# A change to a kernel

A Trainium2 kernel in Tile for eight cores. Each change is traced through the code before it is run; then its result is given, and at the end why.

## The inputs

The reference program's inputs, by name, type and shape, before any split over the cores:

~~~text
x: bfloat16 [128, 128, 256]
adj: bfloat16 [128, 128, 128]
L0_gnn_w_se: bfloat16 [3, 256]
L0_gnn_b_se: bfloat16 [3]
L0_gnn_conv1_w: bfloat16 [256, 256, 1]
L0_gnn_bn1_g: bfloat16 [256]
L0_gnn_bn1_b: bfloat16 [256]
L0_gnn_bn1_m: bfloat16 [256]
L0_gnn_bn1_v: bfloat16 [256]
L0_gnn_conv2_w: bfloat16 [256, 256, 17]
L0_gnn_bn2_g: bfloat16 [256]
L0_gnn_bn2_b: bfloat16 [256]
L0_gnn_bn2_m: bfloat16 [256]
L0_gnn_bn2_v: bfloat16 [256]
L0_gnn_w_msg: bfloat16 [256, 256]
L0_gnn_b_msg: bfloat16 [256]
L0_gnn_w_ih: bfloat16 [768, 512]
L0_gnn_b_ih: bfloat16 [768]
L0_gnn_w_hh: bfloat16 [768, 256]
L0_gnn_b_hh: bfloat16 [768]
L1_gnn_W1: bfloat16 [5, 256, 512]
L1_gnn_b1: bfloat16 [5, 512]
L1_gnn_W2: bfloat16 [5, 512, 256]
L1_gnn_b2: bfloat16 [5, 256]
L1_gnn_fusion_w: bfloat16 [5]
~~~

## The kernel

This version passes the check below.

~~~python
import numpy as np
import ml_dtypes
import concourse.bass as bass
import concourse.tile as tile
from concourse import mybir
BF = mybir.dt.bfloat16
F32 = mybir.dt.float32
ALU = mybir.AluOpType
ACT = mybir.ActivationFunctionType
AX = mybir.AxisListType
RG = [list(range(8))]
EPS = 1e-5
GROUPS = [list(range(25)), list(range(9)), [0, 9, 10, 11, 12, 13, 14],
          [6, 7, 8, 12, 13, 14], [3, 4, 5, 9, 10, 11]]
GN = [25, 9, 7, 6, 6]
GOFF = [0, 100, 136, 164, 188, 212]
NC_ = 212
def input_shard_spec():
    ax = ("core_a", "core_b", "hbm")
    return {"x": (ax, None, None), "adj": (ax, None, None)}
def _tables():
    t = {}
    t["ident"] = np.eye(128)
    sel = np.zeros((128, NC_))
    for g, idx in enumerate(GROUPS):
        for j in range(4):
            for i, n in enumerate(idx):
                sel[32 * j + n, GOFF[g] + j * GN[g] + i] = 1
    t["sel"] = sel
    pm = np.zeros((128, 5, 32))
    for g, idx in enumerate(GROUPS):
        for j in range(4):
            for n in idx:
                pm[32 * j + n, g, idx] = 1
    t["pmask"] = pm.reshape(128, 160)
    t["eye32"] = np.tile(np.eye(32), (4, 1))
    bm = np.zeros((128, 4))
    for j in range(4):
        bm[32 * j:32 * j + 32, j] = 1
    t["bmask"] = bm
    g1 = np.zeros((128, 112))
    gid = np.array([g for g in range(1, 5) for _ in range(4 * GN[g])])
    g1[:112] = (gid[:, None] == gid[None, :])
    for g in range(1, 5):
        g1[111 + g] = gid == g
    t["g1"] = g1
    ind = np.zeros((128, 5))
    ind[np.arange(112), gid] = 1
    t["ind"] = ind
    sc0 = np.zeros((128, 128))
    sc0[:100] = sel[:, :100].T
    sc1 = np.zeros((128, 128))
    sc1[:112] = sel[:, 100:].T
    t["scat0"] = sc0
    t["scat1"] = sc1
    t["ones"] = np.ones((128, 128))
    off, o = {}, 0
    for k, v in t.items():
        off[k] = (o, v.shape[1])
        o += v.shape[1]
    return np.concatenate(list(t.values()), 1).astype(ml_dtypes.bfloat16), off
def kernel(tc, ins, outs):
    nc = tc.nc
    x, adj, out = ins["x"], ins["adj"], outs[0]
    MM, TR = nc.tensor.matmul, nc.tensor.transpose
    tab_np, toff = _tables()
    tab_d = nc.inline_tensor(tab_np, name="consttab")
    import contextlib
    st = contextlib.ExitStack()
    with st:
        P = st.enter_context(tc.sbuf_pool(name="persist", bufs=1))
        pp = st.enter_context(tc.psum_pool(name="pp", bufs=6))
        tp = st.enter_context(tc.psum_pool(name="tp", bufs=2))
        tab = P.tile([128, tab_np.shape[1]], BF, name="tab")
        nc.scalar.dma_start(out=tab[:, 0:128], in_=tab_d[:, 0:128])
        def T(k):
            o, w = toff[k]
            return tab[:, o:o + w]
        ident = T("ident")
        xt = P.tile([128, 4, 4, 256], BF, name="xt")
        xr = x.rearrange("(g j) n d -> j n g d", j=4)
        for c in range(4):
            for j in range(4):
                nc.sync.dma_start(out=xt[32 * j:32 * j + 32, c, :, :], in_=xr[j, 32 * c:32 * c + 32])
        vec = P.tile([64, 128], BF, name="vec")
        nc.vector.memset(vec[:], 0.0)
        vro = {}
        r = 0
        for nm, pat in (("L0_gnn_bn1_g", 2), ("L0_gnn_bn1_b", 2), ("L0_gnn_bn1_m", 2), ("L0_gnn_bn1_v", 2),
                        ("L0_gnn_bn2_g", 2), ("L0_gnn_bn2_b", 2), ("L0_gnn_bn2_m", 2), ("L0_gnn_bn2_v", 2),
                        ("L0_gnn_b_ih", 6), ("L0_gnn_b_hh", 6)):
            nc.gpsimd.dma_start(out=vec[r:r + pat, :], in_=ins[nm].rearrange("(a p) -> a p", p=128))
            vro[nm] = r
            r += pat
        nc.gpsimd.dma_start(out=vec[r:r + 6, :], in_=ins["L0_gnn_w_se"].rearrange("s (k p) -> (s k) p", p=128))
        vro["w_se"] = r
        r += 6
        nc.gpsimd.dma_start(out=vec[r:r + 20, :], in_=ins["L1_gnn_b1"].rearrange("g (m p) -> (g m) p", p=128))
        vro["b1"] = r
        r += 20
        msgb = P.tile([1, 2, 256], BF, name="msgb")
        for i in range(2):
            nc.gpsimd.dma_start(out=msgb[:, i, :], in_=ins["L0_gnn_b_msg"].rearrange("(o d) -> o d", o=1))
        bse = P.tile([128, 3], BF, name="bse")
        nc.gpsimd.dma_start(out=bse[:], in_=ins["L0_gnn_b_se"].rearrange("(o d) -> o d", o=1).broadcast_to([128, 3]))
        fw = P.tile([128, 5], BF, name="fw")
        nc.gpsimd.dma_start(out=fw[:], in_=ins["L1_gnn_fusion_w"].rearrange("(o d) -> o d", o=1).broadcast_to([128, 5]))
        nc.scalar.dma_start(out=tab[:, 128:], in_=tab_d[:, 128:])
        nat_cm = tc.sbuf_pool(name="nat", bufs=1)
        N = nat_cm.__enter__()
        wmsg_n = N.tile([128, 2, 256], BF, name="wmsg_n")
        nc.scalar.dma_start(out=wmsg_n[:], in_=ins["L0_gnn_w_msg"].rearrange("(a p) i -> p a i", p=128))
        c1_n = N.tile([128, 2, 256], BF, name="c1_n")
        nc.scalar.dma_start(out=c1_n[:], in_=ins["L0_gnn_conv1_w"].rearrange("(a p) i k -> p a (i k)", p=128))
        c2_n = N.tile([128, 2, 256, 17], BF, name="c2_n")
        for a in range(2):
            nc.scalar.dma_start(out=c2_n[:, a], in_=ins["L0_gnn_conv2_w"][128 * a:128 * a + 128])
        adj_n = N.tile([128, 16, 128], BF, name="adj_n")
        nc.sync.dma_start(out=adj_n[:], in_=adj.rearrange("b n m -> n b m"))
        whh_n = N.tile([128, 6, 256], BF, name="whh_n")
        nc.sync.dma_start(out=whh_n[:], in_=ins["L0_gnn_w_hh"].rearrange("(a p) i -> p a i", p=128))
        wih_n = N.tile([128, 6, 512], BF, name="wih_n")
        nc.sync.dma_start(out=wih_n[:], in_=ins["L0_gnn_w_ih"].rearrange("(a p) i -> p a i", p=128))
        adjP = P.tile([128, 4, 32], BF, name="adjP")
        ar = adj.rearrange("(g j) n m -> j n g m", j=4)
        for j in range(4):
            nc.gpsimd.dma_start(out=adjP[32 * j:32 * j + 32], in_=ar[j, 0:32, :, 0:32])
        w1 = P.tile([128, 5, 2, 512], BF, name="w1")
        nc.sync.dma_start(out=w1[:], in_=ins["L1_gnn_W1"].rearrange("g (k p) e -> p g k e", p=128))
        w2 = P.tile([128, 5, 4, 256], BF, name="w2")
        nc.sync.dma_start(out=w2[:], in_=ins["L1_gnn_W2"].rearrange("g (k p) e -> p g k e", p=128))
        mhalf = P.tile([128, 20], F32, name="mhalf")
        nc.gpsimd.memset(mhalf[:], -0.5)
        def rsqrt_eps(dst, var, n, shape_tmp):
            t = P.tile([128, n], F32, name=shape_tmp)
            nc.gpsimd.tensor_scalar(out=t[:], in0=var, scalar1=EPS, scalar2=None, op0=ALU.add)
            nc.gpsimd.tensor_tensor(out=dst, in0=t[:], in1=mhalf[:, 0:n], op=ALU.pow)
        hT = P.tile([128, 2, 16, 128], BF, name="hT")
        st6 = P.tile([128, 16, 6], F32, name="st6")
        mv = P.tile([128, 16, 2], F32, name="mv")
        rstd = P.tile([128, 16], F32, name="rstd")
        xn = N.tile([128, 4, 4, 256], BF, name="xn")
        for c in range(4):
            for g in range(4):
                nc.vector.bn_stats(out=st6[:, 4 * c + g, :], in_=xt[:, c, g, :])
            for g in range(4):
                nc.vector.bn_aggr(out=mv[:, 4 * c + g, :], in_=st6[:, 4 * c + g, :])
            rsqrt_eps(rstd[:, 4 * c:4 * c + 4], mv[:, 4 * c:4 * c + 4, 1], 4, f"rt{c}")
            for g in range(4):
                i = 4 * c + g
                nc.vector.tensor_scalar(out=xn[:, c, g, :], in0=xt[:, c, g, :], scalar1=mv[:, i, 0:1],
                                        scalar2=rstd[:, i:i + 1], op0=ALU.subtract, op1=ALU.mult)
            ps = tp.tile([128, 2, 4, 128], BF, name="tps", tag="tp")
            for k in range(2):
                for g in range(4):
                    TR(ps[:, k, g, :], xn[:, c, g, 128 * k:128 * k + 128], ident)
            nc.scalar.activation(out=hT[:, :, :, 32 * c:32 * c + 32],
                                 in_=ps[:].rearrange("p k g (j n) -> p k (g j) n", n=32), func=ACT.Relu)
        ps = tp.tile([128, 64], BF, name="vps", tag="tp")
        TR(ps[:], vec[:], ident[0:64, 0:64])
        vT = P.tile([128, 64], F32, name="vT")
        nc.vector.tensor_copy(vT[:], ps[:])
        wse = P.tile([128, 3, 2], BF, name="wse")
        nc.vector.tensor_copy(wse[:], vT[:, vro["w_se"]:vro["w_se"] + 6].rearrange("p (s k) -> p s k", k=2))
        bnv = P.tile([128, 4], F32, name="bnv")
        bni = P.tile([128, 4], F32, name="bni")
        for i, nm in enumerate(("L0_gnn_bn1_v", "L0_gnn_bn2_v")):
            nc.vector.tensor_copy(bnv[:, 2 * i:2 * i + 2], vT[:, vro[nm]:vro[nm] + 2])
        rsqrt_eps(bni[:], bnv[:], 4, "bnt")
        bsc = P.tile([128, 4], F32, name="bsc")
        bbi = P.tile([128, 4], F32, name="bbi")
        for i, q in enumerate(("L0_gnn_bn1_", "L0_gnn_bn2_")):
            s = slice(2 * i, 2 * i + 2)
            vv = lambda nm: vT[:, vro[q + nm]:vro[q + nm] + 2]
            nc.vector.tensor_mul(bsc[:, s], bni[:, s], vv("g"))
            nc.vector.tensor_mul(bbi[:, s], bsc[:, s], vv("m"))
            nc.vector.tensor_sub(bbi[:, s], vv("b"), bbi[:, s])
        brz = P.tile([128, 4], F32, name="brz")
        nc.vector.tensor_add(brz[:], vT[:, vro["L0_gnn_b_ih"]:vro["L0_gnn_b_ih"] + 4],
                             vT[:, vro["L0_gnn_b_hh"]:vro["L0_gnn_b_hh"] + 4])
        bin_ = vT[:, vro["L0_gnn_b_ih"] + 4:vro["L0_gnn_b_ih"] + 6]
        bhn = vT[:, vro["L0_gnn_b_hh"] + 4:vro["L0_gnn_b_hh"] + 6]
        b1T = vT[:, vro["b1"]:vro["b1"] + 20]
        flip = [0]
        def evac(dst, src):
            flip[0] ^= 1
            if flip[0]:
                nc.vector.tensor_copy(dst, src)
            else:
                nc.scalar.copy(dst, src)
        def wtrans(nat, na, nk, name):
            w = P.tile([128, nk, na * 128], BF, name=name)
            per = 8 // na if na <= 4 else 1
            for k0 in range(0, nk, per):
                kk = min(per, nk - k0)
                ps = tp.tile([128, kk, na * 128], BF, name="wps", tag="tp")
                for k in range(kk):
                    for a in range(na):
                        TR(ps[:, k, 128 * a:128 * a + 128], nat[:, a, 128 * (k0 + k):128 * (k0 + k) + 128], ident)
                evac(w[:, k0:k0 + kk, :], ps[:])
            return w
        c1T = wtrans(c1_n, 2, 2, "c1T")
        wmT = wtrans(wmsg_n, 2, 2, "wmT")
        c1p = P.tile([128, 2, 16, 144], BF, name="c1p")
        nc.gpsimd.memset(c1p[:, :, :, 0:8], 0.0)
        nc.gpsimd.memset(c1p[:, :, :, 136:144], 0.0)
        for m in range(2):
            for q in range(4):
                ps = pp.tile([128, 4, 128], F32, name="c1ps", tag="pp")
                for k in range(2):
                    MM(ps[:], c1T[:, k, 128 * m:128 * m + 128], hT[:, k, 4 * q:4 * q + 4, :], start=k == 0, stop=k == 1)
                nc.scalar.activation(out=c1p[:, m, 4 * q:4 * q + 4, 8:136], in_=ps[:], func=ACT.Relu,
                                     bias=bbi[:, m:m + 1], scale=bsc[:, m:m + 1])
        msg = P.tile([128, 16, 256], BF, name="msg")
        sps = tp.tile([128, 16, 3], F32, name="sps", tag="tp")
        ones = T("ones")
        for q in range(8):
            ps = pp.tile([128, 2, 256], F32, name="mps", tag="pp")
            MM(ps[:], ones[0:1, :], msgb[:], start=True, stop=False)
            for i in range(2):
                b = 2 * q + i
                for k in range(2):
                    MM(ps[:, i, :], hT[:, k, b, :], wmT[:, k, :], start=False, stop=(i == 1 and k == 1))
            nc.scalar.activation(out=msg[:, 2 * q:2 * q + 2, :], in_=ps[:], func=ACT.Relu)
        for b in range(16):
            for k in range(2):
                MM(sps[:, b, :], hT[:, k, b, :], wse[:, :, k], start=k == 0, stop=k == 1)
        sf = P.tile([128, 16, 3], F32, name="sf")
        nc.vector.tensor_tensor(out=sf[:], in0=sps[:], in1=bse[:].unsqueeze(1).broadcast_to([128, 16, 3]), op=ALU.add)
        AL = N.tile([128, 16, 32], BF, name="AL")
        AR = N.tile([128, 16, 32], BF, name="AR")
        nc.gpsimd.memset(AL[:], 0.0)
        nc.gpsimd.memset(AR[:], 0.0)
        nc.gpsimd.memset(AL[:, :, 5:7], -1.0)
        nc.gpsimd.memset(AR[:, :, 3:5], 1.0)
        nc.vector.tensor_copy(AR[:, :, 0:3], sf[:])
        nc.vector.tensor_scalar_mul(AL[:, :, 0:3], AR[:, :, 0:3], 2.0)
        s2 = P.tile([128, 16, 3], F32, name="s2")
        nc.vector.tensor_mul(s2[:], AR[:, :, 0:3], AR[:, :, 0:3])
        sq = P.tile([128, 16], F32, name="sq")
        nc.vector.reduce_sum(out=sq[:], in_=s2[:], axis=AX.X)
        sqh = AR[:, :, 5]
        nc.vector.tensor_copy(sqh, sq[:])
        sql = P.tile([128, 16], F32, name="sql")
        nc.vector.tensor_sub(sql[:], sq[:], sqh)
        nc.vector.tensor_copy(AR[:, :, 6], sql[:])
        nc.vector.tensor_scalar_mul(AL[:, :, 3:5], AR[:, :, 5:7], -1.0)
        ALT = N.tile([128, 4, 128], BF, name="ALT")
        ART = N.tile([128, 4, 128], BF, name="ART")
        ps = tp.tile([128, 2, 4, 128], BF, name="aps", tag="tp")
        for s, src in enumerate((AL, AR)):
            for g in range(4):
                TR(ps[:, s, g, :], src[:, 4 * g:4 * g + 4, :], ident)
        nc.vector.tensor_copy(ALT[:], ps[:, 0])
        nc.vector.tensor_copy(ART[:], ps[:, 1])
        E = N.tile([128, 4, 4, 128], BF, name="E")
        for j in range(4):
            ps = pp.tile([128, 4, 128], F32, name="eps", tag="pp")
            sl = slice(32 * j, 32 * j + 32)
            for g in range(4):
                MM(ps[:, g, :], ALT[sl, g, :], ART[sl, g, :], start=True, stop=True, tile_position=(32 * j, 0))
            nc.scalar.activation(out=E[:, :, j, :], in_=ps[:], func=ACT.Exp)
        At = P.tile([128, 16, 128], BF, name="At")
        for hf in range(2):
            ps = tp.tile([128, 8, 128], BF, name="adps", tag="tp")
            for b in range(8):
                TR(ps[:, b, :], adj_n[:, 8 * hf + b, :], ident)
            nc.vector.tensor_mul(At[:, 8 * hf:8 * hf + 8, :],
                                 E[:, 2 * hf:2 * hf + 2].rearrange("p g j n -> p (g j) n"), ps[:])
        nmpT = P.tile([128, 2, 16, 128], BF, name="nmpT")
        for k in range(2):
            for q in range(4):
                ps = pp.tile([128, 4, 128], F32, name="nps", tag="pp")
                for i in range(4):
                    b = 4 * q + i
                    MM(ps[:, i, :], msg[:, b, 128 * k:128 * k + 128], At[:, b, :], start=True, stop=True)
                evac(nmpT[:, k, 4 * q:4 * q + 4, :], ps[:])
        c2T = P.tile([128, 2, 17, 256], BF, name="c2T")
        for k in range(2):
            for t0 in range(0, 17, 4):
                tn = min(4, 17 - t0)
                ps = tp.tile([128, tn, 256], BF, name="c2ps", tag="tp")
                for t in range(tn):
                    for a in range(2):
                        TR(ps[:, t, 128 * a:128 * a + 128], c2_n[:, a, 128 * k:128 * k + 128, t0 + t], ident)
                evac(c2T[:, k, t0:t0 + tn, :], ps[:])
        wihT = wtrans(wih_n, 6, 4, "wihT")
        whhT = wtrans(whh_n, 6, 2, "whhT")
        adjE = N.tile([128, 4, 32], BF, name="adjE")
        nc.vector.tensor_tensor(out=adjE[:], in0=adjP[:], in1=T("eye32").unsqueeze(1).broadcast_to([128, 4, 32]), op=ALU.add)
        t5 = N.tile([128, 5, 4, 32], BF, name="t5")
        nc.vector.tensor_tensor(out=t5[:], in0=adjE[:].unsqueeze(1).broadcast_to([128, 5, 4, 32]),
                                in1=T("pmask").rearrange("p (a m) -> p a m", m=32).unsqueeze(2).broadcast_to([128, 5, 4, 32]),
                                op=ALU.mult)
        deg = N.tile([128, 20], F32, name="deg")
        nc.vector.reduce_sum(out=deg[:], in_=t5[:].rearrange("p a g m -> p (a g) m"), axis=AX.X)
        dz = N.tile([128, 20], F32, name="dz")
        nc.vector.tensor_scalar(out=dz[:], in0=deg[:], scalar1=0.0, scalar2=None, op0=ALU.is_equal)
        nc.vector.tensor_add(deg[:], deg[:], dz[:])
        dinv = N.tile([128, 20], F32, name="dinv")
        nc.gpsimd.tensor_tensor(out=dinv[:], in0=deg[:], in1=mhalf[:], op=ALU.pow)
        nc.vector.tensor_scalar(out=dz[:], in0=dz[:], scalar1=-1.0, scalar2=1.0, op0=ALU.mult, op1=ALU.add)
        nc.vector.tensor_mul(dinv[:], dinv[:], dz[:])
        Bn = N.tile([128, 20, 32], BF, name="Bn")
        nc.vector.tensor_tensor(out=Bn[:], in0=t5[:].rearrange("p a g m -> p (a g) m"),
                                in1=dinv[:].unsqueeze(2).broadcast_to([128, 20, 32]), op=ALU.mult)
        BD = N.tile([128, 20, 4, 32], BF, name="BD")
        for j in range(4):
            nc.vector.tensor_scalar(out=BD[:, :, j, :], in0=Bn[:], scalar1=T("bmask")[:, j:j + 1], scalar2=None, op0=ALU.mult)
        P1 = P.tile([128, 4, NC_], BF, name="P1")
        P2a = P.tile([128, 4, 100], BF, name="P2a")
        P2b = P.tile([128, 4, 112], BF, name="P2b")
        o_ones, o_g1 = toff["ones"][0], toff["g1"][0]
        for g in range(4):
            nc.sync.dma_start(out=P2a[100:101, g, :], in_=tab_d[0:1, o_ones:o_ones + 100])
            nc.sync.dma_start(out=P2b[112:116, g, :], in_=tab_d[112:116, o_g1:o_g1 + 112])
        sel = T("sel")
        dv3 = dinv[:].rearrange("p (a g) -> p a g", g=4)
        for hf in range(2):
            ps = pp.tile([128, 2, 256], F32, name="p1ps", tag="pp")
            for i in range(2):
                for a in range(5):
                    MM(ps[:, i, GOFF[a]:GOFF[a + 1]], BD[:, 4 * a + 2 * hf + i, :, :], sel[:, GOFF[a]:GOFF[a + 1]],
                       start=True, stop=True)
            for a in range(5):
                w_ = GOFF[a + 1] - GOFF[a]
                nc.vector.tensor_tensor(out=P1[:, 2 * hf:2 * hf + 2, GOFF[a]:GOFF[a + 1]], in0=ps[:, :, GOFF[a]:GOFF[a + 1]],
                                        in1=dv3[:, a, 2 * hf:2 * hf + 2].unsqueeze(2).broadcast_to([128, 2, w_]), op=ALU.mult)
        ps = pp.tile([128, 4, 128], F32, name="p2ps", tag="pp")
        for g in range(4):
            MM(ps[0:100, g, 0:100], sel[:, 0:100], P1[:, g, 0:100], start=True, stop=True)
        nc.vector.tensor_copy(P2a[0:100], ps[0:100, :, 0:100])
        ps = pp.tile([128, 4, 128], F32, name="p3ps", tag="pp")
        for g in range(4):
            MM(ps[0:112, g, 0:112], sel[:, 100:212], P1[:, g, 100:212], start=True, stop=True)
        nc.vector.tensor_tensor(out=P2b[0:112], in0=ps[0:112, :, 0:112],
                                in1=T("g1")[0:112].unsqueeze(1).broadcast_to([112, 4, 112]), op=ALU.mult)
        fmx = P.tile([128, 1], F32, name="fmx")
        nc.vector.reduce_max(out=fmx[:], in_=fw[:], axis=AX.X)
        nfm = P.tile([128, 1], F32, name="nfm")
        nc.vector.tensor_scalar_mul(nfm[:], fmx[:], -1.0)
        fe = P.tile([128, 5], F32, name="fe")
        nc.scalar.activation(out=fe[:], in_=fw[:], func=ACT.Exp, bias=nfm[:, 0:1])
        fs = P.tile([128, 1], F32, name="fs")
        nc.vector.reduce_sum(out=fs[:], in_=fe[:], axis=AX.X)
        fr = P.tile([128, 1], F32, name="fr")
        nc.vector.reciprocal(fr[:], fs[:])
        nc.vector.tensor_scalar(out=fe[:], in0=fe[:], scalar1=fr[:, 0:1], scalar2=None, op0=ALU.mult)
        fi = P.tile([128, 5], F32, name="fi")
        nc.vector.tensor_mul(fi[:], fe[:], T("ind"))
        nw1 = P.tile([128, 1], F32, name="nw1")
        nc.vector.reduce_sum(out=nw1[:], in_=fi[:], axis=AX.X)
        nw0 = fe[:, 0:1]
        nat_cm.__exit__(None, None, None)
        xcT = P.tile([128, 2, 16, 128], BF, name="xcT")
        W = st.enter_context(tc.sbuf_pool(name="work", bufs=2, reuse_waits="tile"))
        for m in range(2):
            pss = [pp.tile([128, 4, 128], F32, name=f"cps{q}", tag="pp") for q in range(4)]
            for k in range(2):
                for t in range(17):
                    for q in range(4):
                        MM(pss[q][:], c2T[:, k, t, 128 * m:128 * m + 128], c1p[:, k, 4 * q:4 * q + 4, t:t + 128],
                           start=(k == 0 and t == 0), stop=(k == 1 and t == 16))
            for q in range(4):
                tmp = W.tile([128, 4, 128], F32, name="ctmp")
                nc.vector.scalar_tensor_tensor(out=tmp[:], in0=pss[q][:], scalar=bsc[:, 2 + m:3 + m],
                                               in1=hT[:, m, 4 * q:4 * q + 4, :], op0=ALU.mult, op1=ALU.add)
                nc.scalar.activation(out=xcT[:, m, 4 * q:4 * q + 4, :], in_=tmp[:], func=ACT.Relu,
                                     bias=bbi[:, 2 + m:3 + m])
        R = st.enter_context(tc.sbuf_pool(name="recv", bufs=2, reuse_waits="tile"))
        def gather_out(fin, c):
            every = R.tile([128, 8, 4, 256], BF, name="every")
            with tc.collective(replica_groups=RG, shared_outs=[every[:]], sems=1) as cc:
                (recv,) = cc.sems
                cc.remote_dma_broadcast_einops(every[:], fin[:], remote_sem=recv, repeat="R p g d -> S p R g d")
                cc.wait_inc(recv, 16, acquire=[every[:]])
            orr = out.rearrange("(r g j) n d -> j n r g d", j=4, g=4)
            for j in range(4):
                eng = nc.sync if j % 2 else nc.scalar
                eng.dma_start(out=orr[j, 32 * c:32 * c + 32].rearrange("n r g d -> n (r g) d"),
                              in_=every[32 * j:32 * j + 32].rearrange("n r g d -> n (r g) d"))
        x1f = P.tile([128, 4, 256], F32, name="x1f")
        def gru(c):
            ns = slice(32 * c, 32 * c + 32)
            oT = W.tile([128, 2, 16, 32], BF, name="oT")
            rhs = [xcT[:, 0, :, ns], xcT[:, 1, :, ns], nmpT[:, 0, :, ns], nmpT[:, 1, :, ns]]
            hh = [hT[:, 0, :, ns], hT[:, 1, :, ns]]
            for m in range(2):
                def gate(off, ih, wh):
                    ps = pp.tile([128, 16, 32], F32, name="gps", tag="pp")
                    o = off + 128 * m
                    ops = []
                    if wh:
                        ops += [(whhT[:, k, o:o + 128], hh[k]) for k in range(2)]
                    if ih:
                        ops += [(wihT[:, k, o:o + 128], rhs[k]) for k in range(4)]
                    for i, (l, r_) in enumerate(ops):
                        MM(ps[:], l, r_, start=i == 0, stop=i == len(ops) - 1)
                    return ps
                pr = gate(0, True, True)
                pn = gate(512, False, True)
                pi = gate(512, True, False)
                pz = gate(256, True, True)
                rr = W.tile([128, 16, 32], BF, name="rr")
                nc.scalar.activation(out=rr[:], in_=pr[:], func=ACT.Sigmoid, bias=brz[:, m:m + 1])
                zz = W.tile([128, 16, 32], BF, name="zz")
                nc.scalar.activation(out=zz[:], in_=pz[:], func=ACT.Sigmoid, bias=brz[:, 2 + m:3 + m])
                t1 = W.tile([128, 16, 32], F32, name="t1")
                nc.vector.scalar_tensor_tensor(out=t1[:], in0=pn[:], scalar=bhn[:, m:m + 1], in1=rr[:],
                                               op0=ALU.add, op1=ALU.mult)
                t2 = W.tile([128, 16, 32], F32, name="t2")
                nc.vector.tensor_add(t2[:], pi[:], t1[:])
                nn = W.tile([128, 16, 32], BF, name="nn")
                nc.scalar.activation(out=nn[:], in_=t2[:], func=ACT.Tanh, bias=bin_[:, m:m + 1])
                dd = W.tile([128, 16, 32], BF, name="dd")
                nc.vector.tensor_sub(dd[:], hh[m], nn[:])
                nc.vector.tensor_mul(dd[:], dd[:], zz[:])
                nc.vector.tensor_add(oT[:, m], dd[:], nn[:])
            fin = x1f if c == 0 else W.tile([128, 4, 256], BF, name="fin")
            ps = tp.tile([128, 4, 256], BF, name="ops", tag="tp")
            for g in range(4):
                for m in range(2):
                    TR(ps[:, g, 128 * m:128 * m + 128], oT[:, m, 4 * g:4 * g + 4, :], ident)
            nc.vector.tensor_add(fin[:], ps[:], xt[:, c])
            if c:
                gather_out(fin, c)
        gru(0)
        def l1():
            s6 = W.tile([128, 4, 6], F32, name="s6")
            m2 = W.tile([128, 4, 2], F32, name="m2")
            rs = W.tile([128, 4], F32, name="rs")
            for g in range(4):
                nc.vector.bn_stats(out=s6[:, g, :], in_=x1f[:, g, :])
                nc.vector.bn_aggr(out=m2[:, g, :], in_=s6[:, g, :])
            rsqrt_eps(rs[:], m2[:, :, 1], 4, "rtl1")
            nm = W.tile([128, 4], F32, name="nm")
            nc.vector.scalar_tensor_tensor(out=nm[:], in0=m2[:, :, 0], scalar=-1.0, in1=rs[:], op0=ALU.mult, op1=ALU.mult)
            h2 = P.tile([128, 4, 256], BF, name="h2")
            for g in range(4):
                nc.scalar.activation(out=h2[:, g, :], in_=x1f[:, g, :], func=ACT.Relu, bias=nm[:, g:g + 1],
                                     scale=rs[:, g:g + 1])
            hm = P.tile([128, 2, 4, NC_], BF, name="hm")
            for k in range(2):
                for hf in range(2):
                    ps = pp.tile([128, 2, NC_], F32, name="hmps", tag="pp")
                    for i in range(2):
                        g = 2 * hf + i
                        MM(ps[:, i, :], h2[:, g, 128 * k:128 * k + 128], P1[:, g, :], start=True, stop=True)
                    evac(hm[:, k, 2 * hf:2 * hf + 2, :], ps[:])
            H1 = P.tile([128, 4, 4, NC_], BF, name="H1")
            for a in range(5):
                w_ = GOFF[a + 1] - GOFF[a]
                cs = slice(GOFF[a], GOFF[a + 1])
                for em in range(4):
                    ps = pp.tile([128, 4, w_], F32, name="h1ps", tag="pp")
                    for k in range(2):
                        MM(ps[:], w1[:, a, k, 128 * em:128 * em + 128], hm[:, k, :, cs], start=k == 0, stop=k == 1)
                    bb = b1T[:, 4 * a + em:4 * a + em + 1]
                    if em % 2:
                        nc.scalar.activation(out=H1[:, em, :, cs], in_=ps[:], func=ACT.Relu, bias=bb)
                    else:
                        nc.vector.tensor_scalar(out=H1[:, em, :, cs], in0=ps[:], scalar1=bb, scalar2=0.0,
                                                op0=ALU.add, op1=ALU.max)
            S2T = P.tile([128, 2, 4, NC_], BF, name="S2T")
            for a in range(5):
                w_ = GOFF[a + 1] - GOFF[a]
                cs = slice(GOFF[a], GOFF[a + 1])
                for k in range(2):
                    ps = pp.tile([128, 4, w_], F32, name="s2ps", tag="pp")
                    for em in range(4):
                        MM(ps[:], w2[:, a, em, 128 * k:128 * k + 128], H1[:, em, :, cs], start=em == 0, stop=em == 3)
                    evac(S2T[:, k, :, cs], ps[:])
            b2d = ins["L1_gnn_b2"]
            fin = P.tile([128, 4, 256], BF, name="fin0")
            for g in range(4):
                sa = P.tile([128, 256], BF, name=f"sa{g}")
                sb = P.tile([128, 256], BF, name=f"sb{g}")
                nc.gpsimd.dma_start(out=sa[100:101, :], in_=b2d[0:1, :])
                nc.gpsimd.dma_start(out=sb[112:116, :], in_=b2d[1:5, :])
                ps = tp.tile([128, 2, 256], BF, name="stps", tag="tp")
                for k in range(2):
                    TR(ps[0:100, 0, 128 * k:128 * k + 128], S2T[:, k, g, 0:100], ident)
                    TR(ps[0:112, 1, 128 * k:128 * k + 128], S2T[:, k, g, 100:212], ident)
                evac(sa[0:100, :], ps[0:100, 0])
                evac(sb[0:112, :], ps[0:112, 1])
                p2 = pp.tile([128, 2, 256], F32, name="m2ps", tag="pp")
                MM(p2[0:100, 0, :], P2a[0:101, g, :], sa[0:101, :], start=True, stop=True)
                MM(p2[0:112, 1, :], P2b[0:116, g, :], sb[0:116, :], start=True, stop=True)
                ra = W.tile([128, 256], BF, name="ra")
                rb = W.tile([128, 256], BF, name="rb")
                nc.scalar.activation(out=ra[0:100], in_=p2[0:100, 0, :], func=ACT.Relu, scale=nw0[0:100])
                nc.scalar.activation(out=rb[0:112], in_=p2[0:112, 1, :], func=ACT.Relu, scale=nw1[0:112])
                p3 = pp.tile([128, 256], F32, name="scps", tag="pp")
                MM(p3[:], T("scat0")[0:100, :], ra[0:100], start=True, stop=False)
                MM(p3[:], T("scat1")[0:112, :], rb[0:112], start=False, stop=True)
                nc.vector.tensor_add(fin[:, g, :], p3[:], x1f[:, g, :])
            gather_out(fin, 0)
        l1()
        for c in range(1, 4):
            gru(c)
~~~

## The check

Each version is built for the chip and then run in the instruction-level simulator with its race detector on. The run must end, and the outputs must be finite and agree with the reference within bounds. A version can fail by a data race, a semaphore race, a deadlock, NaN or inf, wrong values, a read of memory that it has not written, or a refusal by the build. The simulator fills memory that was never written with NaN and refuses most reads of bytes that still belong to an earlier tile. Tile gives a tile its slot at its first write; tiles of one tag take their slots in the order in which the code first writes them, while other ready work may be reordered; a deadlock over slots is found when the kernel is built.

## Change 1, to the kernel above

~~~diff
--- before.py
+++ after.py
@@ -3,6 +3,7 @@
 import concourse.bass as bass
 import concourse.tile as tile
 from concourse import mybir
+from concourse.replica_groups import get_cc_xor_peer_info
 BF = mybir.dt.bfloat16
 F32 = mybir.dt.float32
 ALU = mybir.AluOpType
@@ -69,19 +70,27 @@
     st = contextlib.ExitStack()
     with st:
         P = st.enter_context(tc.sbuf_pool(name="persist", bufs=1))
+        C_cm = tc.sbuf_pool(name="conv", bufs=1)
         pp = st.enter_context(tc.psum_pool(name="pp", bufs=6))
         tp = st.enter_context(tc.psum_pool(name="tp", bufs=2))
         tab = P.tile([128, tab_np.shape[1]], BF, name="tab")
-        nc.scalar.dma_start(out=tab[:, 0:128], in_=tab_d[:, 0:128])
+        nc.sync.dma_start(out=tab[:, 0:128], in_=tab_d[:, 0:128])
         def T(k):
             o, w = toff[k]
             return tab[:, o:o + w]
         ident = T("ident")
+        C = C_cm.__enter__()
+        nat_cm = tc.sbuf_pool(name="nat", bufs=1)
+        N = nat_cm.__enter__()
+        c1_n = N.tile([128, 2, 256], BF, name="c1_n")
+        nc.scalar.dma_start(out=c1_n[:], in_=ins["L0_gnn_conv1_w"].rearrange("(a p) i k -> p a (i k)", p=128))
         xt = P.tile([128, 4, 4, 256], BF, name="xt")
-        xr = x.rearrange("(g j) n d -> j n g d", j=4)
-        for c in range(4):
+        xr = x.rearrange("(j g) (c n) d -> j n (g c) d", g=4, n=32)
+        for gh in range(2):
             for j in range(4):
-                nc.sync.dma_start(out=xt[32 * j:32 * j + 32, c, :, :], in_=xr[j, 32 * c:32 * c + 32])
+                eng = nc.sync if j % 2 == 0 else nc.scalar
+                eng.dma_start(out=xt[32 * j:32 * j + 32, 2 * gh:2 * gh + 2].rearrange("p g c d -> p (g c) d"),
+                              in_=xr[j, :, 8 * gh:8 * gh + 8])
         vec = P.tile([64, 128], BF, name="vec")
         nc.vector.memset(vec[:], 0.0)
         vro = {}
@@ -98,37 +107,43 @@
         nc.gpsimd.dma_start(out=vec[r:r + 20, :], in_=ins["L1_gnn_b1"].rearrange("g (m p) -> (g m) p", p=128))
         vro["b1"] = r
         r += 20
-        msgb = P.tile([1, 2, 256], BF, name="msgb")
-        for i in range(2):
-            nc.gpsimd.dma_start(out=msgb[:, i, :], in_=ins["L0_gnn_b_msg"].rearrange("(o d) -> o d", o=1))
-        bse = P.tile([128, 3], BF, name="bse")
-        nc.gpsimd.dma_start(out=bse[:], in_=ins["L0_gnn_b_se"].rearrange("(o d) -> o d", o=1).broadcast_to([128, 3]))
-        fw = P.tile([128, 5], BF, name="fw")
-        nc.gpsimd.dma_start(out=fw[:], in_=ins["L1_gnn_fusion_w"].rearrange("(o d) -> o d", o=1).broadcast_to([128, 5]))
-        nc.scalar.dma_start(out=tab[:, 128:], in_=tab_d[:, 128:])
-        nat_cm = tc.sbuf_pool(name="nat", bufs=1)
-        N = nat_cm.__enter__()
         wmsg_n = N.tile([128, 2, 256], BF, name="wmsg_n")
-        nc.scalar.dma_start(out=wmsg_n[:], in_=ins["L0_gnn_w_msg"].rearrange("(a p) i -> p a i", p=128))
-        c1_n = N.tile([128, 2, 256], BF, name="c1_n")
-        nc.scalar.dma_start(out=c1_n[:], in_=ins["L0_gnn_conv1_w"].rearrange("(a p) i k -> p a (i k)", p=128))
+        nc.sync.dma_start(out=wmsg_n[:], in_=ins["L0_gnn_w_msg"].rearrange("(a p) i -> p a i", p=128))
         c2_n = N.tile([128, 2, 256, 17], BF, name="c2_n")
         for a in range(2):
-            nc.scalar.dma_start(out=c2_n[:, a], in_=ins["L0_gnn_conv2_w"][128 * a:128 * a + 128])
-        adj_n = N.tile([128, 16, 128], BF, name="adj_n")
-        nc.sync.dma_start(out=adj_n[:], in_=adj.rearrange("b n m -> n b m"))
+            nc.sync.dma_start(out=c2_n[:, a], in_=ins["L0_gnn_conv2_w"][128 * a:128 * a + 128])
+        msgb = P.tile([1, 2, 256], BF, name="msgb")
+        nc.sync.dma_start(out=msgb[:], in_=ins["L0_gnn_b_msg"].rearrange("(o i d) -> o i d", o=1, i=1).broadcast_to([1, 2, 256]))
+        nc.sync.dma_start(out=tab[:, 128:], in_=tab_d[:, 128:])
+        bse = P.tile([128, 3], BF, name="bse")
+        nc.sync.dma_start(out=bse[:], in_=ins["L0_gnn_b_se"].rearrange("(o d) -> o d", o=1).broadcast_to([128, 3]))
+        adj_n = N.tile([128, 8, 2, 128], BF, name="adj_n")
+        nc.sync.dma_start(out=adj_n[:], in_=adj.rearrange("b n m -> (b n m)").rearrange("(q p r m) -> p q r m", p=128, r=2, m=128))
         whh_n = N.tile([128, 6, 256], BF, name="whh_n")
         nc.sync.dma_start(out=whh_n[:], in_=ins["L0_gnn_w_hh"].rearrange("(a p) i -> p a i", p=128))
         wih_n = N.tile([128, 6, 512], BF, name="wih_n")
         nc.sync.dma_start(out=wih_n[:], in_=ins["L0_gnn_w_ih"].rearrange("(a p) i -> p a i", p=128))
         adjP = P.tile([128, 4, 32], BF, name="adjP")
-        ar = adj.rearrange("(g j) n m -> j n g m", j=4)
+        ar = adj.rearrange("(j g) n m -> j n g m", g=4)
         for j in range(4):
-            nc.gpsimd.dma_start(out=adjP[32 * j:32 * j + 32], in_=ar[j, 0:32, :, 0:32])
+            nc.sync.dma_start(out=adjP[32 * j:32 * j + 32], in_=ar[j, 0:32, :, 0:32])
         w1 = P.tile([128, 5, 2, 512], BF, name="w1")
         nc.sync.dma_start(out=w1[:], in_=ins["L1_gnn_W1"].rearrange("g (k p) e -> p g k e", p=128))
         w2 = P.tile([128, 5, 4, 256], BF, name="w2")
         nc.sync.dma_start(out=w2[:], in_=ins["L1_gnn_W2"].rearrange("g (k p) e -> p g k e", p=128))
+        fw = P.tile([128, 5], BF, name="fw")
+        nc.sync.dma_start(out=fw[:], in_=ins["L1_gnn_fusion_w"].rearrange("(o d) -> o d", o=1).broadcast_to([128, 5]))
+        P1 = P.tile([128, 4, NC_], BF, name="P1")
+        P2a = P.tile([128, 4, 100], BF, name="P2a")
+        P2b = P.tile([128, 4, 112], BF, name="P2b")
+        SA = P.tile([128, 4, 256], BF, name="SA")
+        SB = P.tile([128, 4, 256], BF, name="SB")
+        o_ones, o_g1 = toff["ones"][0], toff["g1"][0]
+        b2d = ins["L1_gnn_b2"]
+        nc.sync.dma_start(out=P2a[100:101], in_=tab_d[0:1, o_ones:o_ones + 100].unsqueeze(1).broadcast_to([1, 4, 100]))
+        nc.sync.dma_start(out=P2b[112:116], in_=tab_d[112:116, o_g1:o_g1 + 112].unsqueeze(1).broadcast_to([4, 4, 112]))
+        nc.sync.dma_start(out=SA[100:101], in_=b2d[0:1, :].unsqueeze(1).broadcast_to([1, 4, 256]))
+        nc.sync.dma_start(out=SB[112:116], in_=b2d[1:5, :].unsqueeze(1).broadcast_to([4, 4, 256]))
         mhalf = P.tile([128, 20], F32, name="mhalf")
         nc.gpsimd.memset(mhalf[:], -0.5)
         def rsqrt_eps(dst, var, n, shape_tmp):
@@ -140,22 +155,23 @@
         mv = P.tile([128, 16, 2], F32, name="mv")
         rstd = P.tile([128, 16], F32, name="rstd")
         xn = N.tile([128, 4, 4, 256], BF, name="xn")
-        for c in range(4):
-            for g in range(4):
-                nc.vector.bn_stats(out=st6[:, 4 * c + g, :], in_=xt[:, c, g, :])
-            for g in range(4):
-                nc.vector.bn_aggr(out=mv[:, 4 * c + g, :], in_=st6[:, 4 * c + g, :])
-            rsqrt_eps(rstd[:, 4 * c:4 * c + 4], mv[:, 4 * c:4 * c + 4, 1], 4, f"rt{c}")
-            for g in range(4):
-                i = 4 * c + g
-                nc.vector.tensor_scalar(out=xn[:, c, g, :], in0=xt[:, c, g, :], scalar1=mv[:, i, 0:1],
+        hTv = hT[:].rearrange("p k (j g) (c n) -> p k g j c n", g=4, n=32)
+        for g in range(4):
+            for c in range(4):
+                nc.vector.bn_stats(out=st6[:, 4 * g + c, :], in_=xt[:, g, c, :])
+            for c in range(4):
+                nc.vector.bn_aggr(out=mv[:, 4 * g + c, :], in_=st6[:, 4 * g + c, :])
+            rsqrt_eps(rstd[:, 4 * g:4 * g + 4], mv[:, 4 * g:4 * g + 4, 1], 4, f"rt{g}")
+            for c in range(4):
+                i = 4 * g + c
+                nc.vector.tensor_scalar(out=xn[:, g, c, :], in0=xt[:, g, c, :], scalar1=mv[:, i, 0:1],
                                         scalar2=rstd[:, i:i + 1], op0=ALU.subtract, op1=ALU.mult)
             ps = tp.tile([128, 2, 4, 128], BF, name="tps", tag="tp")
             for k in range(2):
-                for g in range(4):
-                    TR(ps[:, k, g, :], xn[:, c, g, 128 * k:128 * k + 128], ident)
-            nc.scalar.activation(out=hT[:, :, :, 32 * c:32 * c + 32],
-                                 in_=ps[:].rearrange("p k g (j n) -> p k (g j) n", n=32), func=ACT.Relu)
+                for c in range(4):
+                    TR(ps[:, k, c, :], xn[:, g, c, 128 * k:128 * k + 128], ident)
+            for k in range(2):
+                nc.scalar.activation(out=hTv[:, k, g], in_=ps[:, k].rearrange("p c (j n) -> p j c n", n=32), func=ACT.Relu)
         ps = tp.tile([128, 64], BF, name="vps", tag="tp")
         TR(ps[:], vec[:], ident[0:64, 0:64])
         vT = P.tile([128, 64], F32, name="vT")
@@ -201,17 +217,18 @@
             return w
         c1T = wtrans(c1_n, 2, 2, "c1T")
         wmT = wtrans(wmsg_n, 2, 2, "wmT")
-        c1p = P.tile([128, 2, 16, 144], BF, name="c1p")
-        nc.gpsimd.memset(c1p[:, :, :, 0:8], 0.0)
-        nc.gpsimd.memset(c1p[:, :, :, 136:144], 0.0)
+        c1p = C.tile([128, 2, 16, 4, 36], BF, name="c1p")
+        nc.gpsimd.memset(c1p[:, :, :, :, 0:2], 0.0)
+        nc.gpsimd.memset(c1p[:, :, :, :, 34:36], 0.0)
         for m in range(2):
             for q in range(4):
                 ps = pp.tile([128, 4, 128], F32, name="c1ps", tag="pp")
                 for k in range(2):
                     MM(ps[:], c1T[:, k, 128 * m:128 * m + 128], hT[:, k, 4 * q:4 * q + 4, :], start=k == 0, stop=k == 1)
-                nc.scalar.activation(out=c1p[:, m, 4 * q:4 * q + 4, 8:136], in_=ps[:], func=ACT.Relu,
+                nc.scalar.activation(out=c1p[:, m, 4 * q:4 * q + 4, :, 2:34].rearrange("p b f s -> p b s f"),
+                                     in_=ps[:].rearrange("p b (s f) -> p b s f", f=4), func=ACT.Relu,
                                      bias=bbi[:, m:m + 1], scale=bsc[:, m:m + 1])
-        msg = P.tile([128, 16, 256], BF, name="msg")
+        msg = C.tile([128, 16, 256], BF, name="msg")
         sps = tp.tile([128, 16, 3], F32, name="sps", tag="tp")
         ones = T("ones")
         for q in range(8):
@@ -260,13 +277,17 @@
             for g in range(4):
                 MM(ps[:, g, :], ALT[sl, g, :], ART[sl, g, :], start=True, stop=True, tile_position=(32 * j, 0))
             nc.scalar.activation(out=E[:, :, j, :], in_=ps[:], func=ACT.Exp)
-        At = P.tile([128, 16, 128], BF, name="At")
+        At = C.tile([128, 16, 128], BF, name="At")
         for hf in range(2):
-            ps = tp.tile([128, 8, 128], BF, name="adps", tag="tp")
-            for b in range(8):
-                TR(ps[:, b, :], adj_n[:, 8 * hf + b, :], ident)
-            nc.vector.tensor_mul(At[:, 8 * hf:8 * hf + 8, :],
-                                 E[:, 2 * hf:2 * hf + 2].rearrange("p g j n -> p (g j) n"), ps[:])
+            ps = tp.tile([128, 4, 2, 128], BF, name="adps", tag="tp")
+            for q in range(4):
+                for r in range(2):
+                    TR(ps[:, q, r, :], adj_n[:, 4 * hf + q, r, :], ident)
+            for r in range(2):
+                nc.vector.tensor_mul(
+                    At[:, 8 * hf:8 * hf + 8, :].rearrange("p b (n r) -> p r b n", r=2)[:, r],
+                    E[:, 2 * hf:2 * hf + 2].rearrange("p g j (n r) -> p r (g j) n", r=2)[:, r],
+                    ps[:, :, r, :].rearrange("p q (b n) -> p q b n", b=2))
         nmpT = P.tile([128, 2, 16, 128], BF, name="nmpT")
         for k in range(2):
             for q in range(4):
@@ -275,7 +296,7 @@
                     b = 4 * q + i
                     MM(ps[:, i, :], msg[:, b, 128 * k:128 * k + 128], At[:, b, :], start=True, stop=True)
                 evac(nmpT[:, k, 4 * q:4 * q + 4, :], ps[:])
-        c2T = P.tile([128, 2, 17, 256], BF, name="c2T")
+        c2T = C.tile([128, 2, 17, 256], BF, name="c2T")
         for k in range(2):
             for t0 in range(0, 17, 4):
                 tn = min(4, 17 - t0)
@@ -307,13 +328,6 @@
         BD = N.tile([128, 20, 4, 32], BF, name="BD")
         for j in range(4):
             nc.vector.tensor_scalar(out=BD[:, :, j, :], in0=Bn[:], scalar1=T("bmask")[:, j:j + 1], scalar2=None, op0=ALU.mult)
-        P1 = P.tile([128, 4, NC_], BF, name="P1")
-        P2a = P.tile([128, 4, 100], BF, name="P2a")
-        P2b = P.tile([128, 4, 112], BF, name="P2b")
-        o_ones, o_g1 = toff["ones"][0], toff["g1"][0]
-        for g in range(4):
-            nc.sync.dma_start(out=P2a[100:101, g, :], in_=tab_d[0:1, o_ones:o_ones + 100])
-            nc.sync.dma_start(out=P2b[112:116, g, :], in_=tab_d[112:116, o_g1:o_g1 + 112])
         sel = T("sel")
         dv3 = dinv[:].rearrange("p (a g) -> p a g", g=4)
         for hf in range(2):
@@ -353,36 +367,120 @@
         nw0 = fe[:, 0:1]
         nat_cm.__exit__(None, None, None)
         xcT = P.tile([128, 2, 16, 128], BF, name="xcT")
+        C2_cm = tc.sbuf_pool(name="conv2", bufs=1, reuse_waits="tile")
+        C2 = C2_cm.__enter__()
+        CW_cm = tc.sbuf_pool(name="cwork", bufs=2, reuse_waits="tile")
+        CW = CW_cm.__enter__()
+        X = [c1p[:, :, :, f, :] for f in range(4)]
+        SH = [128, 2, 16, 36]
+        F = {}
+        lo, hi = slice(0, 35), slice(1, 36)
+        def sub(nm, a, b, w, eng):
+            t = C2.tile(SH, BF, name=nm)
+            eng.tensor_tensor(out=t[:, :, :, 0:w], in0=a, in1=b, op=ALU.subtract)
+            return t
+        wt = c2T[:, :, 0:16, :].rearrange("p k (a t) o -> p t k a o", t=4)
+        def wadd(nm, a, b, eng):
+            t = C2.tile([128, 2, 4, 256], BF, name=nm)
+            eng.tensor_tensor(out=t[:], in0=a, in1=b, op=ALU.add)
+            return t
+        V, G = nc.vector, nc.gpsimd
+        Wt = {(1, 1): wt[:, 0], (1, 3): wt[:, 1], (3, 1): wt[:, 2], (3, 3): wt[:, 3]}
+        w21 = wadd("w21", wt[:, 0], wt[:, 2], V)
+        w23 = wadd("w23", wt[:, 1], wt[:, 3], V)
+        Wt[2, 1], Wt[2, 3] = w21[:], w23[:]
+        Wt[2, 2] = wadd("w22", w21[:], w23[:], V)[:]
+        Wt[1, 2] = wadd("w12", wt[:, 0], wt[:, 1], G)[:]
+        Wt[3, 2] = wadd("w32", wt[:, 2], wt[:, 3], G)[:]
+        F[2, 2] = X[3]
+        F[1, 2] = sub("F12", X[1][..., lo], X[3][..., lo], 35, V)[:]
+        F[3, 2] = sub("F32", X[1][..., hi], X[3][..., lo], 35, V)[:]
+        E10 = sub("E10", X[0], X[1], 36, G)[:]
+        E11 = sub("E11", X[2], X[3], 36, V)[:]
+        F[2, 1] = E11
+        F[1, 1] = sub("F11", E10[..., lo], E11[..., lo], 35, V)[:]
+        F[3, 1] = sub("F31", E10[..., hi], E11[..., lo], 35, V)[:]
+        E30 = sub("E30", X[2], X[1], 36, G)[:]
+        E31 = sub("E31", X[0][..., hi], X[3][..., lo], 35, V)[:]
+        F[2, 3] = E31
+        F[1, 3] = sub("F13", E30[..., lo], E31[..., lo], 35, V)[:]
+        F[3, 3] = sub("F33", E30[..., hi], E31[..., lo], 35, V)[:]
+        def prod(j1, j0, m):
+            ps = pp.tile([128, 16, 32], F32, name="cps", tag="pp")
+            ops = [(Wt[j1, j0][:, k, a, 128 * m:128 * m + 128], F[j1, j0][:, k, :, a:a + 32])
+                   for k in range(2) for a in range(4)]
+            if j1 != 2 and j0 != 2:
+                q = (j1 - 1) + (j0 - 1) // 2
+                ops += [(c2T[:, k, 16, 128 * m:128 * m + 128], c1p[:, k, :, q, 4:36]) for k in range(2)]
+            for i, (l, r_) in enumerate(ops):
+                MM(ps[:], l, r_, start=i == 0, stop=i == len(ops) - 1)
+            return ps
+        def wtile(nm):
+            return CW.tile([128, 16, 32], F32, name=nm)
+        hph = hT[:].rearrange("p k b (s f) -> p f k b s", f=4)
+        xph = xcT[:].rearrange("p k b (s f) -> p f k b s", f=4)
+        a22, v20, v21 = {}, {}, {}
+        for m in range(2):
+            ps = prod(2, 2, m)
+            a22[m] = wtile(f"a22")
+            nc.scalar.copy(a22[m][:], ps[:])
+        for m in range(2):
+            ps = prod(1, 2, m)
+            v20[m] = wtile("v20")
+            V.tensor_add(v20[m][:], ps[:], a22[m][:])
+        for m in range(2):
+            ps = prod(3, 2, m)
+            v21[m] = wtile("v21")
+            V.tensor_add(v21[m][:], ps[:], a22[m][:])
+        for j0 in (1, 3):
+            q0 = (j0 - 1) // 2
+            us = {}
+            for m in range(2):
+                ps = prod(2, j0, m)
+                for q1, v in ((0, v20), (1, v21)):
+                    t = wtile(f"tt{q1}")
+                    V.tensor_add(t[:], ps[:], v[m][:])
+                    G.tensor_scalar(out=t[:], in0=t[:], scalar1=bsc[:, 2 + m:3 + m], scalar2=0.0, op0=ALU.mult, op1=ALU.add)
+                    G.tensor_tensor(out=t[:], in0=t[:], in1=hph[:, 2 * q1 + q0, m], op=ALU.add)
+                    us[q1, m] = t
+            for j1 in (1, 3):
+                q1 = (j1 - 1) // 2
+                for m in range(2):
+                    ps = prod(j1, j0, m)
+                    y = wtile("yy")
+                    V.scalar_tensor_tensor(out=y[:], in0=ps[:], scalar=bsc[:, 2 + m:3 + m], in1=us[q1, m][:],
+                                           op0=ALU.mult, op1=ALU.add)
+                    nc.scalar.activation(out=xph[:, 2 * q1 + q0, m], in_=y[:], func=ACT.Relu, bias=bbi[:, 2 + m:3 + m])
+        CW_cm.__exit__(None, None, None)
+        C2_cm.__exit__(None, None, None)
+        C_cm.__exit__(None, None, None)
         W = st.enter_context(tc.sbuf_pool(name="work", bufs=2, reuse_waits="tile"))
-        for m in range(2):
-            pss = [pp.tile([128, 4, 128], F32, name=f"cps{q}", tag="pp") for q in range(4)]
-            for k in range(2):
-                for t in range(17):
-                    for q in range(4):
-                        MM(pss[q][:], c2T[:, k, t, 128 * m:128 * m + 128], c1p[:, k, 4 * q:4 * q + 4, t:t + 128],
-                           start=(k == 0 and t == 0), stop=(k == 1 and t == 16))
-            for q in range(4):
-                tmp = W.tile([128, 4, 128], F32, name="ctmp")
-                nc.vector.scalar_tensor_tensor(out=tmp[:], in0=pss[q][:], scalar=bsc[:, 2 + m:3 + m],
-                                               in1=hT[:, m, 4 * q:4 * q + 4, :], op0=ALU.mult, op1=ALU.add)
-                nc.scalar.activation(out=xcT[:, m, 4 * q:4 * q + 4, :], in_=tmp[:], func=ACT.Relu,
-                                     bias=bbi[:, 2 + m:3 + m])
-        R = st.enter_context(tc.sbuf_pool(name="recv", bufs=2, reuse_waits="tile"))
+        D = st.enter_context(tc.tile_pool(name="obuf", bufs=1, space=bass.MemoryType.DRAM))
+        obs = [D.tile([128, 32, 256], BF, name=f"ob{c}") for c in range(4)]
+        cc = st.enter_context(tc.collective(replica_groups=RG, shared_outs=[o[:] for o in obs], sems=4))
         def gather_out(fin, c):
-            every = R.tile([128, 8, 4, 256], BF, name="every")
-            with tc.collective(replica_groups=RG, shared_outs=[every[:]], sems=1) as cc:
-                (recv,) = cc.sems
-                cc.remote_dma_broadcast_einops(every[:], fin[:], remote_sem=recv, repeat="R p g d -> S p R g d")
-                cc.wait_inc(recv, 16, acquire=[every[:]])
-            orr = out.rearrange("(r g j) n d -> j n r g d", j=4, g=4)
+            ob = obs[c]
+            ns = slice(32 * c, 32 * c + 32)
+            own = out[0:16].rearrange("(j g) n d -> j n g d", g=4)
+            for arm in tc.SwitchCoreId([mybir.EngineType.Pool], n=128):
+                r = arm.logical % 8
+                if r:
+                    peer = get_cc_xor_peer_info(arm.logical, r, node_id_4=arm.node_id_4)
+                    cc.remote_dma(ob[16 * r:16 * r + 16].rearrange("(j g) n d -> j n g d", g=4), fin[:],
+                                  remote_sem=cc.sems[c], pid=peer.peer_pid, routing_id=peer.peer_routing_id,
+                                  dma_engine_mask=peer.peer_dma_mask)
+                else:
+                    n = sum(get_cc_xor_peer_info(arm.logical + q, q, node_id_4=arm.node_id_4).peer_dma_mask.bit_count()
+                            for q in range(1, 8))
+                    cc.wait_entry_barrier(synchronizes=[ob[:]])
+                    cc.wait_inc(cc.sems[c], n, acquire=[ob[:]])
             for j in range(4):
-                eng = nc.sync if j % 2 else nc.scalar
-                eng.dma_start(out=orr[j, 32 * c:32 * c + 32].rearrange("n r g d -> n (r g) d"),
-                              in_=every[32 * j:32 * j + 32].rearrange("n r g d -> n (r g) d"))
+                (nc.sync if j % 2 else nc.scalar).dma_start(out=own[j, ns], in_=fin[32 * j:32 * j + 32])
+            nc.sync.dma_start(out=out[16:, ns].rearrange("b n d -> b (n d)"), in_=ob[16:].rearrange("b n d -> b (n d)"))
         x1f = P.tile([128, 4, 256], F32, name="x1f")
         def gru(c):
             ns = slice(32 * c, 32 * c + 32)
-            oT = W.tile([128, 2, 16, 32], BF, name="oT")
+            oT = W.tile([128, 2, 4, 4, 32], BF, name="oT")
             rhs = [xcT[:, 0, :, ns], xcT[:, 1, :, ns], nmpT[:, 0, :, ns], nmpT[:, 1, :, ns]]
             hh = [hT[:, 0, :, ns], hT[:, 1, :, ns]]
             for m in range(2):
@@ -415,13 +513,14 @@
                 dd = W.tile([128, 16, 32], BF, name="dd")
                 nc.vector.tensor_sub(dd[:], hh[m], nn[:])
                 nc.vector.tensor_mul(dd[:], dd[:], zz[:])
-                nc.vector.tensor_add(oT[:, m], dd[:], nn[:])
+                jg = lambda t: t[:].rearrange("p (j g) n -> p j g n", g=4)
+                nc.vector.tensor_add(oT[:, m].rearrange("p g j n -> p j g n"), jg(dd), jg(nn))
             fin = x1f if c == 0 else W.tile([128, 4, 256], BF, name="fin")
             ps = tp.tile([128, 4, 256], BF, name="ops", tag="tp")
             for g in range(4):
                 for m in range(2):
-                    TR(ps[:, g, 128 * m:128 * m + 128], oT[:, m, 4 * g:4 * g + 4, :], ident)
-            nc.vector.tensor_add(fin[:], ps[:], xt[:, c])
+                    TR(ps[:, g, 128 * m:128 * m + 128], oT[:, m, g], ident)
+            nc.vector.tensor_add(fin[:], ps[:], xt[:, :, c])
             if c:
                 gather_out(fin, c)
         gru(0)
@@ -470,22 +569,17 @@
                     for em in range(4):
                         MM(ps[:], w2[:, a, em, 128 * k:128 * k + 128], H1[:, em, :, cs], start=em == 0, stop=em == 3)
                     evac(S2T[:, k, :, cs], ps[:])
-            b2d = ins["L1_gnn_b2"]
             fin = P.tile([128, 4, 256], BF, name="fin0")
             for g in range(4):
-                sa = P.tile([128, 256], BF, name=f"sa{g}")
-                sb = P.tile([128, 256], BF, name=f"sb{g}")
-                nc.gpsimd.dma_start(out=sa[100:101, :], in_=b2d[0:1, :])
-                nc.gpsimd.dma_start(out=sb[112:116, :], in_=b2d[1:5, :])
                 ps = tp.tile([128, 2, 256], BF, name="stps", tag="tp")
                 for k in range(2):
                     TR(ps[0:100, 0, 128 * k:128 * k + 128], S2T[:, k, g, 0:100], ident)
                     TR(ps[0:112, 1, 128 * k:128 * k + 128], S2T[:, k, g, 100:212], ident)
-                evac(sa[0:100, :], ps[0:100, 0])
-                evac(sb[0:112, :], ps[0:112, 1])
+                evac(SA[0:100, g, :], ps[0:100, 0])
+                evac(SB[0:112, g, :], ps[0:112, 1])
                 p2 = pp.tile([128, 2, 256], F32, name="m2ps", tag="pp")
-                MM(p2[0:100, 0, :], P2a[0:101, g, :], sa[0:101, :], start=True, stop=True)
-                MM(p2[0:112, 1, :], P2b[0:116, g, :], sb[0:116, :], start=True, stop=True)
+                MM(p2[0:100, 0, :], P2a[0:101, g, :], SA[0:101, g, :], start=True, stop=True)
+                MM(p2[0:112, 1, :], P2b[0:116, g, :], SB[0:116, g, :], start=True, stop=True)
                 ra = W.tile([128, 256], BF, name="ra")
                 rb = W.tile([128, 256], BF, name="rb")
                 nc.scalar.activation(out=ra[0:100], in_=p2[0:100, 0, :], func=ACT.Relu, scale=nw0[0:100])
~~~

### Trace

1. Inventory, in diff order.
- New import; pool C ("conv") entered under N.
- `tab[:, 0:128]`, weights and small vectors move to `nc.sync`.
- `xt` becomes [p, g, c, d] with batch (j g).
- `msgb`, `P2a`, `P2b`, `SA`, `SB` are filled by broadcast DMAs.
- `adj_n` is reloaded as (q p r m).
- The LayerNorm loop runs over g and `hT` is written through `hTv`.
- `c1p` becomes [2,16,4,36], by phase.
- `At`, `msg` and `c2T` go to C.
- The conv becomes a nested fast FIR with pools C2 and CW.
- `gather_out` uses DRAM tiles `ob0..3`, one collective and four semaphores.
- `oT` and `fin` follow the new batch order; `sa`/`sb` become `SA`/`SB`.

2. Batch order. `xr` merges (g c): the c step is 32·256 and the g step 128·256 = 4 c steps, so the merge is regular. Partition 32j+n, slot (g,c) holds batch 4j+g, row 32c+n. The transpose gives `ps[d,k,c,(j n)]`, and `hTv[:, k, g]` has axes j, c, n, matching "p c (j n) -> p j c n". `hT` therefore holds natural batches. `adjP` uses "(j g)", `oT[:, m, g]` is [j, n], and `xt[:, :, c]` is [128,4,256]. All agree on partition 32j+n with slot g.

3. Adjacency. Flat row q·256+2p+r gives b = 2q+p//64 and n = 2(p%64)+r. For q=0, p=0, r=1: batch 0, row 1. For q=7, p=127, r=1: batch 15, row 127. After the transpose, `ps[:, :, r, :]` is [128,4,2,64] and the output is [128,8,64]. The traversal order is identical: q then b equals batch 8hf+2q+b. Does the differing dim split matter? Both carry 512 elements per partition in the same order; whether the builder compares shapes is not printed. One operand is in PSUM, so the VectorE limit of one PSUM tensor holds.

4. Small loads. Rows 100 of `P2a`/`SA` and 112:116 of `P2b`/`SB` are written once for all four g; the lower rows come from `evac` or the P1-derived ops before `MM(p2...)`. Every row read, 0:101 and 0:116, has a writer. `msgb` receives both copies in one broadcast.

5. Conv inputs. Slot 2+s of phase f holds x[4s+f]; slots 0:2 and 34:36 are memset. For tap 4a+t and output 4s+q, the slot is s+a plus a carry. Tap 16 reads slots 4:36, as `c1p[:, k, :, q, 4:36]` does.

6. Conv algebra. One level gives y0=(X0−X1)W0+X1(W0+W1) and y1=X1(W0+W1)+(X2−X1)W1.
- `F12`=X1−X3, `F32`=X5−X3 through `hi`, `F22`=X3.
- `E10`=X0−X1, `E11`=X2−X3, `F31`=X4−X5 minus `E11` through `E10[hi]`.
- `E30`=X2−X1, `E31`=X4−X3, and `F13`/`F33` follow.

Weights: (1,1),(1,3),(3,1),(3,3) are taps 0 to 3 of each four, and the sums match. Output (q1,q0) adds products (2,2), (j1,2), (2,j0), (j1,j0). That is `a22`→`v20/v21`, then `tt`, then `yy`. The tap-16 index for j1=3, j0=3 is 2+1=3, correct.

7. Unwritten columns. Tiles of width 35 leave column 35 unwritten. The greatest slice is a=3, columns 3:35. `E31` is used only through `lo` = 0:35. `E10` and `E30`, read through `hi`, are written 36 wide. No NaN column is read.

8. Scaling: `tt` = scale·(sum)+hT; `yy` = scale·P+tt; the Relu adds the bias. This equals the old formula. GpSimd sees only SBUF tiles; VectorE reads `ps`, as the Trainium skill's PSUM page requires, since GpSimd has no PSUM access. Bf16 rounding of sums and differences costs some accuracy; the bound is not printed.

9. Slots. CW has bufs=2: `a22`, `v20`, `v21` each have two tiles (m=0,1). For j0=1, `tt0`/`tt1` take two each and are last read by `yy` before j0=3 writes them. In the conv, `pp` tiles are used one at a time over six banks. No cycle appears.

10. Space, bytes per partition, since the conv phase is large. Persist, with 32-byte padding, sums to 99,488. C is 9,216+8,192+4,096+17,408 = 38,912. C2 is 10·2,304+5·4,096 = 43,520. CW is 6·2·2,048 = 24,576. The total is 206,496 against about 208 KiB usable (the Trainium skill's SBUF page), so it fits by about 6,300. The N phase is 138,400 plus 57,376 and fits. Exit order CW, C2, C is last in, first out.

11. Gather. Arm r≠0 sends to the xor peer logical^r, which is rank 0 of the group, into `ob[16r:16r+16]`. For r=1 that is rows 16:32; for r=7, rows 112:128. Arm 0 computes n as the mask bits of all seven senders and waits once for n on `sems[c]`; each c has its own semaphore, so no increment of another chunk can meet it. `acquire=[ob[:]]` orders the later DMA of `ob[16:]` into `out[16:, ns]`. Rank 0's result is in rank order with own rows 0:16.

12. Do ranks 1 to 7 fail? They copy `ob[16:]`, which nothing sends to them, into their `out[16:]`. Those bytes are unwritten on these ranks, so their copies would hold fill. If only rank 0's output is the result, this is harmless; if every rank's output is compared, NaN or an unwritten read follows. Which ranks are compared is left out. The arms deliberately route all data to rank 0, and no computation reads these copies.

13. Source lifetime. `fin` for c≥1 has two W slots and is read by the arm's remote DMA and the own-row DMA; those are accesses Tile records. `fin0` is persistent. The sender side's wait on the receiver's barrier is inside the helper, not printed; rank 0's `ob[c]` has no earlier user to overwrite.

14. Weighing. The algebra, layouts, slots and space close. The riskiest new access is the copy of `ob[16:]`; on rank 0 `cc.wait_inc(cc.sems[c], n, acquire=[ob[:]])` closes it. On the other ranks it stays open, as do the 4-D against 3-D operand and the rounding. No printed line makes rank 0's result wrong, so a pass is forecast, with the unwritten DRAM read as the main way to be mistaken.

Verdict before the run: it passes the check (chance of passing: 63 in 100).

### Result

The version produced NaN or inf.

~~~text
concourse.bass_interp.WorkerFailure: Worker process crashed during simulation: 3 (exit code 1), 5 (exit code 1)
Worker 3 raised bass_rust.NonfiniteError: ob0_1084 has 917504 nan elements, 100%
(The other workers' errors are in this exception's `raised`, and on stderr.)
~~~

## Trying a fix

Step 12 found this fault. Worker 3's `ob0_1084` is `ob0`, and 917504 = 112·32·256 is all of `ob[16:]`: only rank 0 receives, yet every rank runs the copy after the switch. The copy belongs in the receiving arm, on Pool, the switch's engine.

~~~diff
--- before.py
+++ after.py
@@ -475,7 +475,7 @@
                     cc.wait_entry_barrier(synchronizes=[ob[:]])
                     cc.wait_inc(cc.sems[c], n, acquire=[ob[:]])
+                    nc.gpsimd.dma_start(out=out[16:, ns].rearrange("b n d -> b (n d)"), in_=ob[16:].rearrange("b n d -> b (n d)"))
             for j in range(4):
                 (nc.sync if j % 2 else nc.scalar).dma_start(out=own[j, ns], in_=fin[32 * j:32 * j + 32])
-            nc.sync.dma_start(out=out[16:, ns].rearrange("b n d -> b (n d)"), in_=ob[16:].rearrange("b n d -> b (n d)"))
         x1f = P.tile([128, 4, 256], F32, name="x1f")
         def gru(c):
~~~

Only rank 0 now reads `ob[16:]`, and inside its arm that read waits for the arm's own count `n`, for each of the four chunks. No space is added. The risk is that ranks 1 to 7 leave `out[16:]` unwritten, which fails if their outputs are compared; the design of the change makes rank 0 the likely result. Rounding in the new convolution is untested too. Chance of passing: 66 in 100.

The patched version passed the check.

The run confirms that `ob[16:]` needs reading on rank 0 alone, and that the check accepts `out[16:]` unwritten on ranks 1 to 7; it was not run on a chip. The patch cures the fault, since the copy now stands where the data arrive. It moves the wait from the queue of `nc.sync` to Pool: on rank 0, Pool work queued behind the copy stands behind its wait for `n`. The own-row copies still run on every core.

## Why change 1 failed

The deciding rule comes from the check: memory never written is NaN, and a DMA copy that reads it as bfloat16 fails even where no later computation uses it. The declared wait does not help ranks 1 to 7: a dependent after the join waits for the largest total over the arms, and the join pads the other arms up to it, so their wait is met without any data arriving. Before the change, the broadcast filled `every` on each core.

On a chip those cores would copy stale DRAM bytes into their own unneeded `out`, and rank 0's result would be the same: only the checker objects.

The trace in hindsight. Step 12 reached the place and let it go: "If only rank 0's output is the result, this is harmless". It assumed that only the compared outputs matter. The check lists "NaN or inf" and "a read of memory that it has not written" as failures of their own, whichever outputs are compared. Step 14 then called the unwritten read merely the "main way to be mistaken", although it was certain on every schedule. The patched version passed with those outputs unwritten, so the step was right that they are not needed.

Step 11 is loose in "Arm 0 ... waits once for n". `cc.wait_inc` only declares the count; the later copy waits, and after the join it waits for the padded maximum. In the patched version the copy is inside the arm and waits for that arm's own count.

Step 7 is wrong that "`E31` is used only through `lo`": `F[2, 3] = E31` also feeds `prod(2, j0, m)` for `j0` = 3. Those slices `a:a + 32` end at column 34, which is written, so the step's conclusion holds.

The sums in step 10 hold on recount: 99,488 for persist, 57,376 for N, and 206,496 for the conv phase.

To carry over. When a broadcast becomes a send to one core, check each read left after the per-core switch on every core that receives nothing. In this checker a DMA copy that reads unwritten bfloat16 memory fails even if its result is never compared.
